# A change to a kernel

A Trainium2 kernel in raw Bass. Each change is traced through the code before it is run; then its result is given, and at the end why.

## The inputs

The reference program's inputs, by name, type and shape:

~~~text
x: float32 [4, 64, 128, 128]
L0_conv_w_qkv: float32 [128, 64]
L0_conv_gamma1: float32 [128]
L0_conv_beta1: float32 [128]
L0_conv_pos_relative: float32 [16, 255]
L0_conv_gate_qr: float32 [1]
L0_conv_gate_kr: float32 [1]
L0_conv_gate_v_pos: float32 [1]
L0_conv_gate_v: float32 [1]
L0_conv_gamma_att: float32 [24]
L0_conv_beta_att: float32 [24]
L0_conv_gamma_v: float32 [16]
L0_conv_beta_v: float32 [16]
L1_conv_weight: float32 [64, 64, 3, 3]
L1_conv_pg_weight: float32 [27, 64, 3, 3]
L1_conv_pg_bias: float32 [27]
L2_conv_weight_loc: float32 [64, 64, 3, 3]
L2_conv_weight_L: float32 [64, 64, 9, 9]
L2_conv_bias_loc: float32 [64]
L2_conv_bias_ro: float32 [64]
L2_conv_eps_w: float32 [64, 64, 9]
L2_conv_eps_b: float32 [64]
L3_conv_W1: float32 [64, 64]
L3_conv_b1: float32 [64]
L3_conv_W2: float32 [576, 64]
L3_conv_b2: float32 [576]
L3_conv_alpha: float32 []
~~~

## The kernel

This version passes the check below. Parts that the changes do not touch are left out, as marked.

~~~python
import concourse.bass as bass
from concourse import mybir
from contextlib import ExitStack
import numpy as np
F32 = mybir.dt.float32
BF16 = mybir.dt.bfloat16
I32 = mybir.dt.int32
ALU = mybir.AluOpType
ACT = mybir.ActivationFunctionType
AX = mybir.AxisListType
B, C, H, W = 4, 64, 128, 128
HW = H * W
HALF = H // 2
HEADS, QK, VD = 8, 4, 8
O2 = 128
KK = 9
STEPS = 5
NSEQ = 8
# ... lines 19 to 23 left out
V_GV, V_BV, V_PGB, V_BLOC, V_BRO, V_EPSB, V_B1, V_B2, V_ALPHA, V_W, V_EPS, NVEC = 12, 14, 16, 17, 18, 19, 20, 21, 30, 31, 32, 33
class Steps:
    def __init__(self, eng, sem, start=0):
        self.eng, self.sem, self.start, self.n = eng, sem, start, 0
# ... lines 28 to 35 left out
class Env:
    def __init__(self, nc, ctx):
        self.nc, self.ctx, self.count, self.of_layer = nc, ctx, 0, []
    def sem(self, name):
        self.count += 1
        self.of_layer.append(self.nc.alloc_semaphore(f"{name}_{self.count}"))
        return self.of_layer[-1]
# ... lines 43 to 49 left out
    def sb(self, name, shape, dt=F32):
        return self.ctx.enter_context(self.nc.sbuf_tensor(name, shape, dt))
def load_constants(env, const_dram):
    nc = env.nc
    loaded = env.loaded = env.ctx.enter_context(nc.semaphore("const_loaded"))
    env.loads = 16 * len(const_dram)
# ... lines 56 to 63 left out
    here, stated, link = env.sem("half_loaded0"), env.sem("half_stated"), env.sem("stats_chain")
# ... lines 65 to 90 left out
def group_norm(env, layer):
    nc = env.nc
    moments, summed, var_ready, rooted, link = (env.sem(n) for n in ("gn_moments", "gn_summed", "gn_var", "gn_root", "gn_chain"))
    with (
        nc.sbuf_tensor(f"gn_t{layer}", [128, 4, B], F32) as t,
        nc.psum_tensor(f"gn_p{layer}", [128, 2 * B], F32) as ps,
# ... lines 97 to 123 left out
def qkv_stats(env, x):
    nc = env.nc
    N = 2048
# ... lines 127 to 129 left out
    normed, projected, rectified, stated, link, rooted = (
        env.sem(n) for n in ("x_normed", "qkv_projected", "qkv_rectified", "qkv_stated", "qkv_chain", "qkv_root"))
    kept = env.sem("stats_kept")
    with (
# ... lines 134 to 138 left out
        nc.psum_tensor("qs_p", [128, 2, N], F32) as ps,
# ... lines 140 to 200 left out
def attention_stats(env, x, posrev, v_dram):
# ... lines 202 to 206 left out
        env.sem(n) for n in ("pos_loaded", "pos_grams", "pos_kept", "bc_made", "bc_kept", "ones_set"))
    staged, projected, evacuated, affine, grammed, used, v_scaled, v_stored, link, plink = (
        env.sem(n) for n in ("group_staged", "group_projected", "group_evacuated", "qk_affine", "grammed", "grams_used",
                             "v_affine", "v_stored", "grams_chain", "v_chain"))
    v_ready = env.sem("v_evacuated")
    v_stored1 = env.sem("v_stored1")
    with ExitStack() as m:
# ... lines 214 to 225 left out
        py = m.enter_context(nc.psum_tensor("as_py", [128, 2, 512], F32))
        pg = m.enter_context(nc.psum_tensor("as_pg", [128, 2, 512], F32))
        pb = m.enter_context(nc.psum_tensor("as_pb", [128, 2, 512], F32))
# ... lines 229 to 291 left out
        def _(pe):
# ... lines 293 to 297 left out
            for r in range(8):
# ... lines 299 to 303 left out
                for a in range(8):
                    for j in range(4):
                        p = 4 * (a0 + a) + j
                        w = pt[:, 4 * qk:4 * qk + 4, :, 127 - p].rearrange("p c h -> p (c h)")
                        nc.tensor.matmul(pb[32 * j:32 * j + 32, r % 2, 33 * a:33 * a + 32], w, w, start=True, stop=True,
                                         tile_position=(0, 32 * j))
                        last = nc.tensor.matmul(pb[32 * j:32 * j + 32, r % 2, 33 * a + 32:33 * a + 33], w, one[:, :],
                                                start=True, stop=True, tile_position=(0, 32 * j))
                last.then_inc(tables_made, 1)
            with pe.Fori(0, B * PER) as v:
                for s in range(2):
                    for k in range(2):
# ... lines 316 to 319 left out
                        for n in range(4):
                            last = nc.tensor.matmul(py[:, k, 128 * n:128 * n + 128], xw[:, s, k, n, :], env.wqkv[:, :],
                                                    start=True, stop=True)
                        last.then_inc(projected, 1)
                    for k in range(2):
                        pe.wait_ge(affine, v * 4 + 2 * s + k + 1)
                        pe.wait_ge(used, v * 2 + s)
                        for n in range(4):
                            for q in range(2):
                                y = yt[:, s, k, n, 33 * q:33 * q + 33]
                                last = nc.tensor.matmul(pg[32 * n:32 * n + 32, k, 64 * q:64 * q + 33], y[:, 0:32], y,
# ... lines 331 to 391 left out
def attention_scales(env):
    nc = env.nc
    summed, var_ready, rooted, const_ready, const_made, link = (
        env.sem(n) for n in ("mom_summed", "att_var", "att_root", "att_const", "att_const_bc", "att_chain"))
    count = float(B * W * H * H)
    with ExitStack() as m:
        t = m.enter_context(nc.sbuf_tensor("sc_t", [128, 8, 3], F32))
        ps = m.enter_context(nc.psum_tensor("sc_p", [128, 512], F32))
# ... lines 400 to 445 left out
def split_qk(env, x, y1, y2):
    nc = env.nc
    N = 8 * H
    PER = W // 16
    img = [env.sem("image_loaded0"), env.sem("image_loaded1")]
    staged, projected, rectified, scaled, high, rest, middle, low = (
        env.sem(n) for n in ("sp_staged", "sp_projected", "sp_rectified", "sp_scaled", "sp_high", "sp_rest", "sp_middle", "sp_low"))
    stored = [env.sem("parts_stored0"), env.sem("parts_stored1")]
    with ExitStack() as m:
# ... lines 455 to 461 left out
        ps = m.enter_context(nc.psum_tensor("sp_ps", [128, 2, N], F32))
# ... lines 463 to 514 left out
        def _(pe):
            with pe.Fori(0, B * PER) as v:
                for s in range(2):
                    pe.wait_ge(staged, 2 * v + s + 1)
                    pe.wait_ge(rectified, 2 * v)
                    for n in range(2):
                        last = nc.tensor.matmul(ps[:, s, 512 * n:512 * n + 512], env.wqkv[:, :],
# ... lines 522 to 544 left out
def attention(env, posrev, y1, y2, v_dram, av_d, den_d, vp_d):
    nc = env.nc
    N = NSEQ * H
# ... lines 548 to 550 left out
    stored = [env.sem("block_stored0"), env.sem("block_stored1")]
# ... lines 552 to 557 left out
    GROUPS = ((0, 3), (24, 2), (40, 1))
    with ExitStack() as m:
# ... lines 560 to 562 left out
        X = sb("at_x", [128, 2, NH, H])
# ... lines 564 to 568 left out
        pr = sb("at_pr", [48, 255])
# ... lines 570 to 577 left out
        rows = lambda y, t0, nt, r0, c: y[t0:t0 + nt, r0:r0 + c * HEADS, :]
        @block.sync
        def _(sp):
# ... lines 581 to 587 left out
            def load(k, s):
                px = bass.ds(k * N, N)
                for g, (r0, nt) in enumerate(GROUPS):
                    sp.dma_start(a[r0:r0 + 8 * nt, s, :, :],
                                 y2[0:nt, :, px].rearrange("t (r h) f -> (t r) h f", h=HEADS)).then_inc(arrived[s], 16)
                    q0 = 64 + r0 // 2
                    sp.dma_start(a[q0:q0 + 4 * nt, s, :, :],
                                 y1[0, 0:nt, :, px].rearrange("t (r h) f -> (t r) h f", h=HEADS)).then_inc(arrived[s], 16)
                    for e in range(nt):
                        sp.dma_start(kb[q0 + 4 * e:q0 + 4 * e + 4, s, :, :],
                                     y1[1, g, :, px].rearrange("(r h) f -> r h f", h=HEADS)).then_inc(arrived[s], 16)
# ... lines 599 to 603 left out
            def store(k, s):
                sp.wait_ge(av_out, 4 * k + 4)
                sp.wait_ge(vp_out, 4 * k + 4)
                for j in range(4):
                    src = o1[32 * j:32 * j + 9, s, :, :]
                    every4 = lambda d: d.rearrange("r (a f) p -> r a f p", f=4)[:, :, j, :]
                    sp.dma_start(every4(av_d[bass.ds(k, 1)].rearrange("o c h n p -> (o c) (h n) p")), src[0:8]
                                 ).then_inc(stored[s], 16)
                    sp.dma_start(every4(den_d[bass.ds(k, 1)].rearrange("o h n p -> o (h n) p")), src[8:9]
                                 ).then_inc(stored[s], 16)
                    sp.dma_start(vp_d[bass.ds(k, 1)].rearrange("o c h n p -> (o c) (h n) p")[:, :, 32 * j:32 * j + 32],
                                 o2[32 * j:32 * j + 8, s, :, :]).then_inc(stored[s], 16)
# ... lines 616 to 644 left out
        def _(pe):
            def qk(k, s, q, ts):
                for t in ts:
# ... lines 648 to 653 left out
                    for e in range(4):
                        nh = 16 * q + 4 * t + e
                        c = slice((nh % NSEQ) * H, (nh % NSEQ) * H + H)
                        last = nc.tensor.matmul(pq[:, t % 2, 128 * e:128 * e + 128], kb[64:88, s, nh // NSEQ, c],
# ... lines 658 to 663 left out
            def transposed(k, s, q, t):
# ... lines 665 to 671 left out
                for e in range(4):
                    nh = 16 * q + 4 * t + e
                    last = nc.tensor.transpose(ptt[:, t % 2, 128 * e:128 * e + 128], X[:, s, nh, :], env.ident[:, :])
# ... lines 675 to 681 left out
            def spread(k, s, q, t):
# ... lines 683 to 688 left out
                for e in range(4):
                    last = nc.tensor.matmul(ptt[:, t % 2, 128 * e:128 * e + 128],
# ... lines 691 to 693 left out
            def times_v(k, s, q, t, prev):
# ... lines 695 to 699 left out
                for j in range(4):
                    nh = 16 * q + 4 * t + j
                    at = ((nh % NSEQ) * HEADS + nh // NSEQ) * 9
                    last = nc.tensor.matmul(pvv[32 * j:32 * j + 9, 0, 128 * t:128 * t + 128], vt[:, s, at:at + 9],
# ... lines 704 to 706 left out
            def times_vpos(k, s, f, prev):
# ... lines 708 to 712 left out
                for i in range(8):
                    for j in range(4):
                        p = 32 * j + 8 * f + i
                        last = nc.tensor.matmul(pvv[32 * j:32 * j + 8, 0, 64 * i:64 * i + 64], pv[:, :, 127 - p],
                                                X[:, s, :, p], start=True, stop=True, tile_position=(0, 32 * j))
                last.then_inc(vp_done, 1)
            def relative(k, s, r):
# ... lines 720 to 724 left out
                for i in range(8):
                    p = 8 * r + i
                    last = nc.tensor.matmul(prr[:, r % 2, 64 * i:64 * i + 64], rel[:, 127 - p:255 - p],
# ... lines 728 to 876 left out
def normalise_attention(env, av_d, den_d, vp_d, zav_d, zvp_d):
    nc = env.nc
    N = 2 * NSEQ * H
    PER = 4
    loaded = [env.sem("nz_loaded0"), env.sem("nz_loaded1")]
    stored = [env.sem("nz_stored0"), env.sem("nz_stored1")]
    den_in, turned, den_out = env.sem("sums_loaded"), env.sem("sums_inverted"), env.sem("sums_stored")
    av_ready, vp_ready, stated, kept, link = (
        env.sem(n) for n in ("nz_av", "nz_vp", "nz_stated", "nz_kept", "nz_chain"))
    summed, var_ready, rooted = env.sem("z_summed"), env.sem("z_var"), env.sem("z_root")
    with ExitStack() as m:
        sb = lambda n, s, d=F32: m.enter_context(nc.sbuf_tensor(n, s, d))
        av, vp, den = sb("nz_av", [128, 2, N]), sb("nz_vp", [128, 2, N]), sb("nz_den", [128, 2, N])
        inv = sb("nz_inv", [128, B, NSEQ * H])
# ... lines 891 to 893 left out
        ps = m.enter_context(nc.psum_tensor("nz_ps", [128, 512], F32))
        block = m.enter_context(nc.Block())
        def load(eng, b, i, s):
            for half in range(2):
                for e in range(2):
                    k = b * 16 + half * 8 + i * 2 + e
                    dst = lambda d: d[64 * half:64 * half + 64, s, e * 1024:e * 1024 + 1024]
                    src = lambda d: d[bass.ds(k, 1)].rearrange("o c h n p -> (o h) c (n p)")
                    eng.dma_start(dst(av), src(av_d)).then_inc(loaded[s], 16)
                    eng.dma_start(dst(vp), src(vp_d)).then_inc(loaded[s], 16)
                    eng.dma_start(dst(den), den_d[bass.ds(k, 1)].rearrange("o h n p -> (o h) (n p)")
                                  .rearrange("h (c f) -> h c f", c=1).broadcast_to([HEADS, VD, NSEQ * H])).then_inc(loaded[s], 16)
# ... lines 906 to 984 left out
def add_attention(env, x, zav_d, zvp_d, x1):
# ... lines 986 to 988 left out
    stored = [env.sem("aa_stored0"), env.sem("aa_stored1")]
    scaled, mixed, summed, stated, aggregated, kept = (
        env.sem(n) for n in ("aa_scaled", "aa_mixed", "aa_summed", "aa_stated", "aa_aggr", "aa_kept"))
    with ExitStack() as m:
# ... lines 993 to 998 left out
        def _(sp):
            def load(b, s):
                for z, d in ((za, zav_d), (zp, zvp_d)):
                    sp.dma_start(z[:, s, :, :], d.rearrange("b s r w p -> b (s r) w p")[bass.ds(b, 1), :, :, P * s:P * s + P]
                                 .rearrange("o r w p -> (o r) w p")).then_inc(loaded[s], 16)
                for half in range(2):
                    sp.dma_start(xs[64 * half:64 * half + 64, s, :, :],
                                 x[bass.ds(b, 1), :, P * s:P * s + P, 64 * half:64 * half + 64].rearrange("o c h w -> (o c) h w")
                                 ).then_inc(loaded[s], 16)
# ... lines 1008 to 1050 left out
def load_padded(sp, xp, x, b, sem, read=None):
# ... lines 1052 to 1063 left out
    for p0, p1, r0, r1 in ((0, 128, 1, H), (0, 64, H, H + 1), (64, 128, 0, 1)):
        v = xp[p0:p1, r0:r1, 1:W + 1]
        c.add(nc.vector.tensor_scalar(v, v, env.gsc[p0:p1, bass.ds(b, 1)], env.gsh[p0:p1, bass.ds(b, 1)], ALU.mult, ALU.add))
def convolve(nc, out, weights, xp, row, steps=None):
    for i in range(6):
        ky, kx = i // 3 * 2, i % 3
        last = nc.tensor.matmul(out, weights[:, i, :], xp[:, bass.ds(row + ky, 4), kx:kx + W], start=(i == 0), stop=(i == 5))
    return last
def deformable(env, x1, pgw, dcw, table, x2):
    nc = env.nc
    G = H // 4
    x_in, wl, cleared, link, normed = (env.sem(n) for n in ("xp_loaded", "dcw_loaded", "borders_cleared", "dc_chain", "xp_normed"))
    xt_done, xt_out, t_stored, z_stored = (env.sem(n) for n in ("xt_done", "xt_out", "table_stored", "table_zeroed"))
    conv_done, conv_out, prt_done, mask_out, idx_ready = (
        env.sem(n) for n in ("offsets_done", "offsets_out", "offsets_turned", "mask_out", "indices_ready"))
# ... lines 1079 to 1081 left out
    st_out, o_done, o_out = (env.sem(n) for n in ("samples_out", "group_done", "group_out"))
    raw_in = [env.sem("raw_loaded0"), env.sem("raw_loaded1")]
# ... lines 1084 to 1086 left out
    with ExitStack() as m:
# ... lines 1088 to 1111 left out
        ps = m.enter_context(nc.psum_tensor("dc_ps", [128, 5, 512], F32))
        block = m.enter_context(nc.Block())
        def pairs(eng, b, params, consume, begin=lambda b: None):
# ... lines 1115 to 1126 left out
        def _(sp):
# ... lines 1128 to 1138 left out
            def begin(b):
                if b:
                    sp.wait_ge(conv_done, b * G)
                sp.dma_start(xp[0:64, 1:H + 1, 1:W + 1], x1[b]).then_inc(x_in, 16)
                sp.dma_start(xp[64:128, 0:H, 1:W + 1], x1[b]).then_inc(x_in, 16)
# ... lines 1144 to 1150 left out
            for b in range(B):
                load_raw = lambda g, s: sp.dma_start(
                    raw[:, s, :], x1.rearrange("b c h w -> b c (h w)")[bass.ds(b, 1), :, bass.ds(g * 512, 512)]
                    .rearrange("o c f -> (o c) f")).then_inc(raw_in[s], 16)
                def params(g, s):
                    load_raw(g, s)
                def consume(g, s):
                    sp.wait_ge(o_out, b * G + g + 1)
# ... lines 1159 to 1182 left out
        def _(act):
# ... lines 1184 to 1192 left out
            for b in range(B):
                def params(g, s):
# ... lines 1195 to 1197 left out
                    nc.scalar.activation(off[0:32, :], pc[:, :], ACT.Identity, bias=env.vecs[0:32, V_PGB:V_PGB + 1]).then_inc(conv_out, 1)
# ... lines 1199 to 1209 left out
        def _(pe):
            pe.wait_ge(wl, 32)
            def begin(b):
                pe.wait_ge(normed, b + 1)
# ... lines 1214 to 1224 left out
            for b in range(B):
# ... lines 1226 to 1235 left out
                def consume(g, s):
# ... lines 1237 to 1245 left out
                    pe.wait_ge(o_out, n)
# ... lines 1247 to 1252 left out
        def _(dve):
# ... lines 1254 to 1270 left out
            def begin(b):
# ... lines 1272 to 1275 left out
                nc.vector.tensor_scalar(base[:, :, :, :], base0[:, :, :, :], 1.0, None, ALU.mult).then_inc(normed, 1)
                dve.wait_ge(normed, b + 1)
                assert c.n == PROLOGUE
            begin(0)
            for b in range(B):
# ... lines 1281 to 1308 left out
                def consume(g, s):
# ... lines 1310 to 1328 left out
                    dve.wait_ge(raw_in[s], (n - s) * 8 + 16)
                    dve.wait_ge(out_st[s], (n - s) * 8)
                    nc.vector.tensor_tensor(xo[:, s, :], po[:, :], raw[:, s, :], ALU.add).then_inc(o_out, 1)
                    dve.wait_ge(o_out, n + 1)
# ... lines 1333 to 1347 left out
def bayes_weights(env, ins, wst, bias):
    nc = env.nc
    loaded, e_ready, e_done, l_done, link = (env.sem(n) for n in ("bw_loaded", "bw_abs", "bw_exp", "bw_ln", "bw_chain"))
    with (
# ... lines 1352 to 1354 left out
        nc.sbuf_tensor("bw_low", [128, KK, KK], F32) as low,
# ... lines 1356 to 1359 left out
    ):
        N = C * KK
        @block.sync
        def _(sp):
            for dst, src in ((L[:, :, :, :], ins["l2_L"]), (loc[:, :, :], ins["l2_loc"]), (eps[:, :, :], ins["l2_eps"]),
                             (low[:, :, :], ins["lower"])):
                sp.dma_start(dst, src).then_inc(loaded, 16)
        @block.scalar
        def _(act):
            act.wait_ge(e_ready, 1)
            nc.scalar.activation(e[:, :], e[:, :], ACT.Exp, scale=-1.0).then_inc(e_done, 1)
# ... lines 1371 to 1373 left out
        def _(dve):
# ... lines 1375 to 1396 left out
            c.run(nc.vector.tensor_tensor(bias, d[:, N:N + 1], env.vecs[:, V_EPSB:V_EPSB + 1], ALU.mult))
            c.add(nc.vector.tensor_tensor(bias, bias, env.vecs[:, V_BLOC:V_BLOC + 1], ALU.add))
            c.run(nc.vector.tensor_tensor(acc[:, :, :], acc[:, :, :], d[:, 0:N].rearrange("p (o a) -> p o a", a=KK), ALU.add))
            c.add(nc.vector.memset(wst[64:128, 3:6, :], 0.0))
            for k in range(KK):
                ky, kx = k // 3, k % 3
                p = slice(64 * (ky % 2), 64 * (ky % 2) + 64)
                c.add(nc.vector.tensor_copy(wst[p, ky // 2 * 3 + kx, :], acc[p, :, k]))
            c.wait()
def convolution(env, ins, x2, x3):
# ... lines 1407 to 1409 left out
    normed, link, conv_done, o_out, stated, kept = (
        env.sem(n) for n in ("cv_x_normed", "cv_chain", "cv_done", "cv_out", "x3_stated", "x3_kept"))
    cleared = env.sem("cv_cleared")
    raw_in = [env.sem("cv_raw_loaded0"), env.sem("cv_raw_loaded1")]
    out_st = [env.sem("x3_stored0"), env.sem("x3_stored1")]
    with ExitStack() as m:
# ... lines 1416 to 1426 left out
        def ahead(eng, load, store):
            load(0, 0)
            with eng.Fori(0, G // 2 - 1) as i:
                load(2 * i + 1, 1)
                store(2 * i, 0)
                load(2 * i + 2, 0)
                store(2 * i + 1, 1)
            load(G - 1, 1)
            store(G - 2, 0)
            store(G - 1, 1)
        @block.sync
        def _(sp):
            def load_image(b):
                sp.wait_ge(cleared, 1)
                sp.dma_start(padded[b % 2][0:64, 1:H + 1, 1:W + 1], x2[b]).then_inc(x_in[b % 2], 16)
                sp.dma_start(padded[b % 2][64:128, 0:H, 1:W + 1], x2[b]).then_inc(x_in[b % 2], 16)
            load_image(0)
            for b in range(B):
# ... lines 1445 to 1448 left out
                def load(g, s):
                    sp.dma_start(raw[:, s, :], flat(x2, b, g)).then_inc(raw_in[s], 16)
                def store(g, s):
                    sp.wait_ge(o_out, b * G + g + 1)
                    sp.dma_start(flat(x3, b, g), xo[:, s, :]).then_inc(out_st[s], 16)
                ahead(sp, load, store)
# ... lines 1455 to 1457 left out
        def _(act):
            act.wait_ge(cleared, 1)
            for b in range(B):
                act.wait_ge(x_in[b % 2], 32 * (b // 2) + 32)
                for p0, p1, r0, r1 in ((0, 128, 1, H), (0, 64, H, H + 1), (64, 128, 0, 1)):
                    v = padded[b % 2][p0:p1, r0:r1, 1:W + 1]
                    nc.scalar.activation(v, v, ACT.Identity, scale=env.gsc[p0:p1, b:b + 1], bias=env.gsh[p0:p1, b:b + 1]
                                         ).then_inc(normed, 1)
        @block.tensor
        def _(pe):
            for b in range(B):
                with pe.Fori(0, G // 2) as i:
                    pe.wait_ge(normed, 3 * b + 3)
                    for s in range(2):
                        pe.wait_ge(o_out, b * G + 2 * i)
                        convolve(nc, po[:, s, :], wst, padded[b % 2], 8 * i + 4 * s).then_inc(conv_done, 1)
        @block.vector
        def _(dve):
            c = Steps(dve, link)
# ... lines 1477 to 1480 left out
            with dve.Fori(0, B) as b:
                with dve.Fori(0, G // 2) as i:
                    for s in range(2):
                        n = b * G + 2 * i + s
                        dve.wait_ge(conv_done, n + 1)
                        dve.wait_ge(raw_in[s], (n - s) * 8 + 16)
                        dve.wait_ge(out_st[s], (n - s) * 8)
                        nc.vector.scalar_tensor_tensor(out=xo[:, s, :], in0=po[:, s, :], scalar=bias[0:64, 0:1], in1=raw[:, s, :],
                                                       op0=ALU.add, op1=ALU.add).then_inc(o_out, 1)
                        dve.wait_ge(kept, n)
                        dve.wait_ge(o_out, n + 1)
                        nc.vector.bn_stats(now[:, s, :], xo[:, s, :]).then_inc(stated, 1)
                        dve.wait_ge(stated, n + 1)
                        nc.vector.tensor_scalar(st[:, :, :].rearrange("p b f -> p (b f)")[:, bass.ds(n * 6, 6)], now[:, s, :],
                                                1.0, None, ALU.mult).then_inc(kept, 1)
            dve.wait_ge(kept, B * G)
            full_moments(env, c, st)
def dynamic_filters(env, ins, x3, out):
# ... lines 1499 to 1505 stand in the diff
    ROWS = CH * R
# ... lines 1507 to 1516 stand in the diff
        "norm_done", "norm_logged", "inverse_seeded", "seed_checked", "chunk_scaled", "chunk_refined", "rows_moved",
        "last_step_added", "df_out"))
    negated = env.sem("alpha_negated")
    with ExitStack() as m:
        sb = lambda n, s, d=F32: m.enter_context(nc.sbuf_tensor(n, s, d))
        h = sb("df_h", [128, H + 2, PW])
        w1, wp, ws = sb("df_w1", [128, 128]), sb("df_wp", [128, 3, 128]), sb("df_ws", [128, 3, 128])
        pair = sb("df_pair", [128, 64])
        t = sb("df_t", [128, 2, N])
        inv, alpha = sb("df_inv", [128, CH, N]), sb("df_alpha", [128, 1])
        pr, sq = sb("df_pr", [128, RING, N]), sb("df_sq", [128, RING, N])
        yr, nr = sb("df_y", [128, 2, CH, N]), sb("df_n", [128, 2, CH, N])
        ro, yo = sb("df_raw", [128, CH, N]), sb("df_o", [128, CH, N])
        p1 = m.enter_context(nc.psum_tensor("df_p1", [128, N], F32))
        py = m.enter_context(nc.psum_tensor("df_py", [128, N], F32))
        pn = m.enter_context(nc.psum_tensor("df_pn", [128, N], F32))
        pk = m.enter_context(nc.psum_tensor("df_pk", [128, BANKS, N], F32))
        block = m.enter_context(nc.Block())
        rows = lambda n: n.rearrange("p (r w) -> p r w", w=W)
        top = lambda n: GROUPS[n // CH][2] * ROWS + n % CH * R
        centre = lambda n: h[:, top(n) + 1:top(n) + 1 + R:2, 1:W + 1]
        alternate = lambda x, b, g, s: x[b].rearrange("c (r two) w -> c r two w", two=2)[:, g * ROWS // 2:(g + 1) * ROWS // 2, s, :]
        def shifted(n, k):
            y = top(n) + (k % 2 if k < 6 else 2)
            kx = k // 2 if k < 6 else k - 6
# ... lines 1542 to 1557 stand in the diff
                sp.dma_start(h[64:128, y:y + ROWS:2, 1:W + 1], h[0:64, y + 1:y + 1 + ROWS:2, 1:W + 1]).then_inc(copied[g], 16)
            sp.wait_ge(link, 3)
            for g in range(GR):
                load(0, g)
# ... lines 1562 to 1593 stand in the diff
                    pe.wait_ge(normed, b * GR + g + 1)
                nc.tensor.matmul(p1[:, :], w1[:, :], centre(n), start=True, stop=True).then_inc(hidden, 1)
            def tap(n, k):
                j = KK * n + k
                if k == 0:
                    pe.wait_ge(active, n + 1)
                if j >= BANKS:
                    pe.wait_ge(squared, j - BANKS + 1)
                if k < 6:
                    p = slice(64 * (k % 2), 64 * (k % 2) + 64)
                    nc.tensor.matmul(pk[:, j % BANKS, :], wp[p, k // 2, :], t[p, n % 2, :], start=True, stop=True,
                                     tile_position=(64 * (k % 2), 0)).then_inc(tapped, 1)
                else:
                    nc.tensor.matmul(pk[:, j % BANKS, :], ws[:, k - 6, :], t[:, n % 2, :], start=True, stop=True).then_inc(tapped, 1)
            def sums(n):
                pe.wait_ge(product, KK * n + KK)
                if n:
                    pe.wait_ge(yjoined, n)
                for k in range(6):
# ... lines 1613 to 1621 stand in the diff
                    pe.wait_ge(njoined, n)
                for s in range(2):
                    last = nc.tensor.matmul(pn[64 * s:64 * s + 64, :], pair[:, :], sq[:, (KK * n + s) % RING, :], start=True, stop=True,
                                            tile_position=(0, 64 * s))
                last.then_inc(nsummed, 1)
            pe.wait_ge(w_in, 64)
            hid(0)
            for n in range(NC):
                for k in range(6):
                    tap(n, k)
                if n:
                    sums(n - 1)
                if n + 1 < NC:
# ... lines 1635 to 1637 left out
            sums(NC - 1)
        @block.scalar
        def _(act):
            for dst, src in ((w1[:, :], ins["l3_w1"]), (wp[:, :, :], ins["l3_wp"]), (ws[:, :, :], ins["l3_ws"]), (pair[:, :], ins["pair"])):
                act.dma_start(dst, src).then_inc(w_in, 16)
            def norm(b, g):
                act.wait_ge(x_in[g], 32 * (b + 1))
                v = h[:, g * ROWS + 1:(g + 1) * ROWS + 1:2, 1:W + 1]
                nc.scalar.activation(v, v, ACT.Identity, scale=env.gsc[:, b:b + 1], bias=env.gsh[:, b:b + 1]).then_inc(normed, 1)
            def gelu(n):
                act.wait_ge(hidden, n + 1)
                if n >= 2:
                    act.wait_ge(tapped, KK * (n - 1))
                nc.scalar.activation(t[:, n % 2, :], p1[:, :], ACT.Gelu, bias=env.vecs[:, V_B1:V_B1 + 1]).then_inc(active, 1)
            def square(n, k):
                j = KK * n + k
                if k == 0 and n >= 2:
                    act.wait_ge(njoined, n - 1)
                if k == 6 and n:
                    act.wait_ge(nsummed, n)
                act.wait_ge(product, j + 1)
                bias = V_B2 + (k // 2 if k < 6 else k - 3)
                nc.scalar.activation(sq[:, j % RING, :], pk[:, j % BANKS, :], ACT.Square, bias=env.vecs[:, bias:bias + 1]
                                     ).then_inc(squared, 1)
            def root(q, i):
                act.wait_ge(njoined, CH * q + 2 * i + 2)
                n = nr[:, q % 2, 2 * i:2 * i + 2, :]
                nc.scalar.activation(n, n, ACT.Sqrt).then_inc(rooted, 1)
# ... lines 1666 to 1673 stand in the diff
                act.wait_ge(logged, 2 * q + i + 1)
                n = inv[:, 2 * i:2 * i + 2, :]
                nc.scalar.activation(n, n, ACT.Exp, scale=-1.0).then_inc(seeded, 1)
            act.wait_ge(env.loaded, env.loads)
            for g in range(GR):
                norm(0, g)
            gelu(0)
            for n in range(NC):
                q, c = n // CH, n % CH
                for k in range(KK):
                    square(n, k)
                    if k == 5 and n + 1 < NC:
# ... lines 1686 to 1692 left out
                    if q >= 2 and (c, k) == (3, 2):
                        b, step, g = GROUPS[q - 2]
                        if step == STEPS - 1 and b + 1 < B:
                            norm(b + 1, g)
            for stage in (root, log, seed):
                for i in range(2):
                    stage(Q - 1, i)
        @block.gpsimd
        def _(pool):
            def add(n, into, other, earlier=0):
                pool.wait_ge(squared, KK * n + other + 1)
                if earlier:
# ... lines 1705 to 1738 stand in the diff
            nc.vector.memset(h[0:64, 0:1, 1:W + 1], 0.0).then_inc(link, 1)
            nc.vector.memset(h[64:128, H:H + 1, 1:W + 1], 0.0).then_inc(link, 1)
            dve.wait_ge(link, 3)
# ... lines 1742 to 1785 stand in the diff
            for n in range(NC):
                q, c = n // CH, n % CH
                b, step, g = GROUPS[q]
                for k in range(KK):
                    j = KK * n + k
                    if k == 0:
                        dve.wait_ge(copied[g], 32 * (b * STEPS + step + 1))
                        if c == 0 and g:
                            dve.wait_ge(copied[g - 1], 32 * (b * STEPS + step + 1))
                    if k == 6 and c == CH - 1 and g + 1 < GR:
                        dve.wait_ge(copied[g + 1], 32 * (b * STEPS + step + 1))
                    dve.wait_ge(tapped, j + 1)
                    bias = V_B2 + (k // 2 if k < 6 else k - 3)
# ... lines 1799 to 1823 stand in the diff
        env.vecs = env.sb("vecs", [128, NVEC])
        env.mv = env.sb("mv", [128, B, 2])
        env.gsc = env.sb("gsc", [128, B])
        env.gsh = env.sb("gsh", [128, B])
        env.gavg = env.sb("gavg", [128, 128])
        env.ident = env.sb("ident", [128, 128])
        env.headsum = env.sb("headsum", [128, 128])
        env.same_head = env.sb("same_head", [128, 33])
        env.wqkv = env.sb("wqkv", [64, O2])
        env.s1 = env.sb("s1", [128, 1])
        env.t1 = env.sb("t1", [128, 1])
        env.tmp = env.sb("tmp", [128, 16])
        env.mom = env.sb("mom", [128, 3, 2])
        env.hconst = env.sb("hconst", [128, HEADS])
        env.alpha = env.sb("alpha", [64, 2])
        env.ab = env.sb("ab", [64, 4])
        env.vavg = env.sb("vavg", [128, 128])
        env.zc = env.sb("zc", [128, 3])
        env.coef = env.sb("coef", [128, 3])
        load_constants(env, [(env.vecs[:, :], ins["vecs"]), (env.gavg[:, :], ins["gavg"]), (env.ident[:, :], ins["ident"]),
# ... lines 1844 to 1849 left out
        v_dram = nc.dram_tensor("v_t", (B, W // 4, H, 4 * HEADS * 9), F32, kind="Internal").ap()
# ... lines 1851 to 1858 left out
        zav_d = nc.dram_tensor("zav_d", (B, 2, 64, W // 2, H), F32, kind="Internal").ap()
        zvp_d = nc.dram_tensor("zvp_d", (B, 2, 64, W // 2, H), F32, kind="Internal").ap()
        x1 = nc.dram_tensor("x1", (B, C, H, W), F32, kind="Internal").ap()
# ... lines 1862 to 1866 left out
        x2 = nc.dram_tensor("x2", (B, C, H, W), F32, kind="Internal").ap()
# ... lines 1868 to 1870 left out
        x3 = nc.dram_tensor("x3", (B, C, H, W), F32, kind="Internal").ap()
        convolution(env, ins, x2, x3)
        group_norm(env, 3)
        dynamic_filters(env, ins, x3, out)
def layout(i):
# ... lines 1876 to 1879 left out
    vecs = np.zeros((128, NVEC), np.float32)
    vecs[:, V_GAMMA1] = f["L0_conv_gamma1"][order]
    vecs[:, V_BETA1] = f["L0_conv_beta1"][order]
    heads = np.arange(128) % 8
    chead = np.arange(128) % 64 // 8
    for j in range(3):
        vecs[:, V_GATT + j] = f["L0_conv_gamma_att"][8 * j + heads]
        vecs[:, V_BATT + j] = f["L0_conv_beta_att"][8 * j + heads]
    for j in range(2):
        vecs[:, V_GV + j] = f["L0_conv_gamma_v"][8 * j + chead]
        vecs[:, V_BV + j] = f["L0_conv_beta_v"][8 * j + chead]
    for v, n in ((V_GATEQ, "gate_qr"), (V_GATEK, "gate_kr"), (V_GATEV, "gate_v"), (V_GATEVP, "gate_v_pos")):
        vecs[:, v] = f["L0_conv_" + n][0]
    taps = np.array([*range(0, 18, 2), *range(1, 18, 2), *range(18, 27)])
    vecs[:27, V_PGB] = f["L1_conv_pg_bias"][taps]
    vecs[:, V_BLOC] = dup(f["L2_conv_bias_loc"])
    vecs[:, V_BRO] = dup(f["L2_conv_bias_ro"])
    vecs[:, V_EPSB] = dup(f["L2_conv_eps_b"])
    vecs[:, V_B1] = dup(f["L3_conv_b1"])
    tap = lambda k: f["L3_conv_b2"][k::9]
    for kx in range(3):
        vecs[:, V_B2 + kx] = np.concatenate([tap(kx), tap(3 + kx)])
        vecs[:, V_B2 + 3 + kx] = dup(tap(6 + kx))
    vecs[:, V_ALPHA] = f["L3_conv_alpha"]
    vecs[:, V_W] = np.arange(128)
    vecs[:, V_EPS] = 1e-6
# ... lines 1906 to 1911 left out
    a = {"x": f["x"], "vecs": vecs, "gavg": gavg, "ident": np.eye(128, dtype=np.float32), "headsum": headsum,
# ... lines 1913 to 1934 left out
    for s in range(2):
        half = slice(64 * s, 64 * s + 64)
# ... lines 1937 to 1955 left out
~~~

## The check

Each version is built for the chip and then run in the instruction-level simulator with its race detector on. The run must end, and the outputs must be finite and agree with the reference within bounds. A version can fail by a data race, a semaphore race, a deadlock, NaN or inf, wrong values, a read of memory that it has not written, or a refusal by the build. The simulator fills memory that was never written with NaN and refuses most reads of bytes that still belong to an earlier tile.

## Change 1, to the kernel above

~~~diff
--- before.py
+++ after.py
@@ -1499,7 +1499,7 @@
     nc = env.nc
     CH, GR, R = 4, 4, 8
     N = R // 2 * W
-    BANKS, RING = 5, 15
+    BANKS, RING, LAG = 5, 15, 6
     GROUPS = [(b, step, g) for b in range(B) for step in range(STEPS) for g in range(GR)]
     Q = len(GROUPS)
     NC = Q * CH
@@ -1507,10 +1507,11 @@
     UPDATED = (STEPS - 1) * GR
     x_in = [env.sem(f"df_x_loaded{g}") for g in range(GR)]
     copied = [env.sem(f"df_rows_copied{g}") for g in range(GR)]
-    w_in, normed, link, raw_in, stored = (env.sem(n) for n in (
-        "df_w_loaded", "df_normed", "df_chain", "df_raw_loaded", "df_stored"))
-    hidden, active, tapped, product, squared, nadded, sadded = (env.sem(n) for n in (
-        "hidden_done", "gelu_done", "tap_done", "product_done", "square_done", "squares_added", "singles_added"))
+    w_in, normed, link = (env.sem(n) for n in ("df_w_loaded", "df_normed", "df_chain"))
+    raw_in = [env.sem(f"df_raw_loaded{i}") for i in range(CH)]
+    stored = [env.sem(f"df_stored{i}") for i in range(CH)]
+    hidden, active, tapped, product, squared, nadded = (env.sem(n) for n in (
+        "hidden_done", "gelu_done", "tap_done", "product_done", "square_done", "squares_added"))
     ysummed, nsummed, yjoined, njoined = (env.sem(n) for n in (
         "products_summed", "squares_summed", "y_joined", "n_joined"))
     rooted, logged, seeded, checked, scaled, refined, moved, stepout, o_out = (env.sem(n) for n in (
@@ -1542,16 +1543,28 @@
             return h[:, y:y + R:2, kx:kx + W]
         def updates(b, step, g):
             return b * UPDATED + (step - 1) * GR + g + 1
+        def wait_update(eng, n):
+            b, step, g = GROUPS[n // CH]
+            if step < STEPS - 1:
+                eng.wait_ge(moved, CH * updates(b, step + 1, g) - CH + n % CH + 1)
+            else:
+                eng.wait_ge(stepout, CH * (b * GR + g) + n % CH + 1)
         @block.sync
         def _(sp):
             def load(b, g):
                 for s in range(2):
                     sp.dma_start(h[64 * s:64 * s + 64, g * ROWS + 1:(g + 1) * ROWS + 1:2, 1:W + 1], alternate(x3, b, g, s)
                                  ).then_inc(x_in[g], 16)
-            def load_raw(b, g):
-                for s in range(2):
-                    sp.dma_start(ro[64 * s:64 * s + 64, :, :].rearrange("p c (r w) -> p (c r) w", w=W), alternate(x3, b, g, s)
-                                 ).then_inc(raw_in, 16)
+            def piece(x, o):
+                b, g, i = o // (CH * GR), o // CH % GR, o % CH
+                return [(alternate(x, b, g, s)[:, R // 2 * i:R // 2 * i + R // 2, :], slice(64 * s, 64 * s + 64)) for s in range(2)]
+            def load_raw(o):
+                for src, p in piece(x3, o):
+                    sp.dma_start(rows(ro[p, o % CH, :]), src).then_inc(raw_in[o % CH], 16)
+            def store(o):
+                sp.wait_ge(o_out, o + 1)
+                for dst, p in piece(out, o):
+                    sp.dma_start(dst, rows(yo[p, o % CH, :])).then_inc(stored[o % CH], 16)
             def copy(g):
                 y = g * ROWS
                 sp.dma_start(h[0:64, y + 2:y + 2 + ROWS:2, 1:W + 1], h[64:128, y + 1:y + 1 + ROWS:2, 1:W + 1]).then_inc(copied[g], 16)
@@ -1562,32 +1575,37 @@
             for g in range(GR):
                 sp.wait_ge(normed, g + 1)
                 copy(g)
+            for o in range(CH):
+                load_raw(o)
             for b, step, g in GROUPS:
-                if step == STEPS - 2 and g == 0:
-                    load_raw(b, 0)
                 if step < STEPS - 1:
                     sp.wait_ge(moved, CH * updates(b, step + 1, g))
                     copy(g)
-                else:
+                    continue
+                for i in range(CH):
+                    o = CH * (b * GR + g) + i
+                    store(o)
+                    if o + CH < CH * B * GR:
+                        load_raw(o + CH)
+                    if i == 1 and g and b + 1 < B:
+                        sp.wait_ge(normed, (b + 1) * GR + g)
+                        copy(g - 1)
+                if b + 1 < B:
                     sp.wait_ge(stepout, CH * (b * GR + g + 1))
-                    if b + 1 < B:
-                        load(b + 1, g)
-                    sp.wait_ge(o_out, CH * (b * GR + g + 1))
-                    for s in range(2):
-                        sp.dma_start(alternate(out, b, g, s), yo[64 * s:64 * s + 64, :, :].rearrange("p c (r w) -> p (c r) w", w=W)
-                                     ).then_inc(stored, 16)
-                    if g + 1 < GR:
-                        load_raw(b, g + 1)
-                    if b + 1 < B:
-                        sp.wait_ge(normed, (b + 1) * GR + g + 1)
+                    load(b + 1, g)
+                    if g == GR - 1:
+                        sp.wait_ge(normed, (b + 2) * GR)
                         copy(g)
-            sp.wait_ge(stored, 32 * B * GR)
+            for i in range(CH):
+                sp.wait_ge(stored[i], 32 * B * GR)
         @block.tensor
         def _(pe):
             def hid(n):
                 b, step, g = GROUPS[n // CH]
                 if n:
                     pe.wait_ge(active, n)
+                if n >= LAG + 1:
+                    wait_update(pe, n - LAG - 1)
                 if step:
                     pe.wait_ge(moved, CH * updates(b, step, g))
                 else:
@@ -1613,9 +1631,10 @@
                     s = k % 2
                     nc.tensor.matmul(py[64 * s:64 * s + 64, :], pair[:, :], pr[:, (KK * n + k) % RING, :], start=(k < 2), stop=False,
                                      tile_position=(0, 64 * s))
-                for s in range(2):
-                    last = nc.tensor.matmul(py[64 * s:64 * s + 64, :], env.ident[:, 64 * s:64 * s + 64],
-                                            pr[:, (KK * n + 8) % RING, :], start=False, stop=True, tile_position=(0, 64 * s))
+                for k in range(6, KK):
+                    for s in range(2):
+                        last = nc.tensor.matmul(py[64 * s:64 * s + 64, :], env.ident[:, 64 * s:64 * s + 64],
+                                                pr[:, (KK * n + k) % RING, :], start=False, stop=(k == KK - 1), tile_position=(0, 64 * s))
                 last.then_inc(ysummed, 1)
                 pe.wait_ge(nadded, 6 * n + 4)
                 if n:
@@ -1666,8 +1685,8 @@
             def log(q, i):
                 act.wait_ge(rooted, 2 * q + i + 1)
                 if q:
+                    act.wait_ge(checked, CH * (q - 1) + 2 * i + 2)
                     act.wait_ge(scaled, CH * (q - 1) + 2 * i + 2)
-                    act.wait_ge(checked, CH * (q - 1) + 2 * i + 2)
                 nc.scalar.activation(inv[:, 2 * i:2 * i + 2, :], nr[:, q % 2, 2 * i:2 * i + 2, :], ACT.Ln,
                                      bias=env.vecs[:, V_EPS:V_EPS + 1]).then_inc(logged, 1)
             def seed(q, i):
@@ -1705,34 +1724,23 @@
                     pool.wait_ge(nadded, 6 * n + earlier)
                 a = sq[:, (KK * n + into) % RING, :]
                 nc.gpsimd.tensor_tensor(a, a, sq[:, (KK * n + other) % RING, :], ALU.add).then_inc(nadded, 1)
-            def singles(n):
-                pool.wait_ge(product, KK * n + 8)
-                a = pr[:, (KK * n + 6) % RING, :]
-                nc.gpsimd.tensor_tensor(a, a, pr[:, (KK * n + 7) % RING, :], ALU.add).then_inc(sadded, 1)
-            def scale(q, i):
+            def scale(n):
+                q, i = n // CH, n % CH
                 pool.wait_ge(seeded, 2 * q + i // 2 + 1)
-                pool.wait_ge(yjoined, CH * q + i + 1)
+                pool.wait_ge(yjoined, n + 1)
                 y = yr[:, q % 2, i, :]
                 nc.gpsimd.tensor_tensor(y, y, inv[:, i, :], ALU.mult).then_inc(scaled, 1)
             for n in range(NC):
-                q, c = n // CH, n % CH
                 add(n, 0, 2)
                 add(n, 1, 3)
-                if q and c == 2:
-                    scale(q - 1, 1)
                 add(n, 0, 4, 1)
                 add(n, 1, 5, 2)
-                if q and c == 2:
-                    scale(q - 1, 2)
-                singles(n)
+                if n >= LAG - 1:
+                    scale(n - LAG + 1)
                 add(n, 6, 7)
-                if q and c == 2:
-                    scale(q - 1, 3)
                 add(n, 6, 8, 5)
-                if q and c == 1:
-                    scale(q - 1, 0)
-            for i in range(CH):
-                scale(Q - 1, i)
+            for n in range(NC - LAG + 1, NC):
+                scale(n)
         @block.vector
         def _(dve):
             nc.vector.memset(h[:, :, 0:PW:PW - 1], 0.0).then_inc(link, 1)
@@ -1742,44 +1750,42 @@
             def join(n):
                 q, c = n // CH, n % CH
                 dve.wait_ge(ysummed, n + 1)
-                dve.wait_ge(sadded, n + 1)
-                nc.vector.tensor_tensor(yr[:, q % 2, c, :], py[:, :], pr[:, (KK * n + 6) % RING, :], ALU.add).then_inc(yjoined, 1)
+                nc.vector.tensor_scalar(yr[:, q % 2, c, :], py[:, :], 1.0, None, ALU.mult).then_inc(yjoined, 1)
                 dve.wait_ge(nsummed, n + 1)
                 dve.wait_ge(nadded, 6 * n + 6)
                 nc.vector.tensor_tensor(nr[:, q % 2, c, :], pn[:, :], sq[:, (KK * n + 6) % RING, :], ALU.add).then_inc(njoined, 1)
-            def check(q, i):
-                n = nr[:, q % 2, i, :]
+            def check(n):
+                q, i = n // CH, n % CH
                 dve.wait_ge(seeded, 2 * q + i // 2 + 1)
-                nc.vector.scalar_tensor_tensor(out=n, in0=n, scalar=env.vecs[:, V_EPS:V_EPS + 1], in1=inv[:, i, :],
+                dve.wait_ge(active, min(n + LAG + 1, NC))
+                if n:
+                    wait_update(dve, n - 1)
+                nc.vector.scalar_tensor_tensor(out=p1[:, :], in0=nr[:, q % 2, i, :], scalar=env.vecs[:, V_EPS:V_EPS + 1], in1=inv[:, i, :],
                                                op0=ALU.add, op1=ALU.mult).then_inc(checked, 1)
-            def refine(q, i):
-                y = yr[:, q % 2, i, :]
-                dve.wait_ge(checked, CH * q + i + 1)
-                dve.wait_ge(scaled, CH * q + i + 1)
-                nc.vector.scalar_tensor_tensor(out=y, in0=nr[:, q % 2, i, :], scalar=-2.0, in1=y, op0=ALU.add, op1=ALU.mult
-                                               ).then_inc(refined, 1)
-            def update(q, i):
-                b, step, g = GROUPS[q]
-                n = CH * q + i
+            def refine(n):
+                dve.wait_ge(checked, n + 1)
+                dve.wait_ge(scaled, n + 1)
+                nc.vector.scalar_tensor_tensor(out=p1[:, :], in0=p1[:, :], scalar=-2.0, in1=yr[:, n // CH % 2, n % CH, :],
+                                               op0=ALU.add, op1=ALU.mult).then_inc(refined, 1)
+            def update(n):
+                b, step, g = GROUPS[n // CH]
                 dve.wait_ge(refined, n + 1)
-                y = rows(yr[:, q % 2, i, :])
                 if step < STEPS - 1:
-                    nc.vector.scalar_tensor_tensor(out=centre(n), in0=y, scalar=alpha[:, 0:1], in1=centre(n), op0=ALU.mult, op1=ALU.add
-                                                   ).then_inc(moved, 1)
+                    nc.vector.scalar_tensor_tensor(out=centre(n), in0=rows(p1[:, :]), scalar=alpha[:, 0:1], in1=centre(n),
+                                                   op0=ALU.mult, op1=ALU.add).then_inc(moved, 1)
                 else:
-                    o = CH * (b * GR + g) + i
+                    o = CH * (b * GR + g) + n % CH
                     if o >= CH:
-                        dve.wait_ge(stored, 32 * (o // CH))
-                    nc.vector.scalar_tensor_tensor(out=rows(yo[:, i, :]), in0=y, scalar=alpha[:, 0:1], in1=centre(n), op0=ALU.mult, op1=ALU.add
-                                                   ).then_inc(stepout, 1)
-            def residual(q, i):
-                b, step, g = GROUPS[q]
-                o = CH * (b * GR + g) + i
-                dve.wait_ge(raw_in, 32 * (o // CH + 1))
-                dve.wait_ge(stepout, o + 1)
-                nc.vector.tensor_tensor(yo[:, i, :], yo[:, i, :], ro[:, i, :], ALU.add).then_inc(o_out, 1)
-            CHECK = {(1, 6): 0, (1, 8): 1, (2, 1): 2, (2, 3): 3}
-            REFINE = {(2, 5): 0, (2, 7): 1, (3, 1): 2, (3, 3): 3}
+                        dve.wait_ge(stored[o % CH], 32 * (o // CH))
+                    nc.vector.scalar_tensor_tensor(out=rows(yo[:, o % CH, :]), in0=rows(p1[:, :]), scalar=alpha[:, 0:1], in1=centre(n),
+                                                   op0=ALU.mult, op1=ALU.add).then_inc(stepout, 1)
+            def residual(n):
+                b, step, g = GROUPS[n // CH]
+                if step == STEPS - 1:
+                    o = CH * (b * GR + g) + n % CH
+                    dve.wait_ge(raw_in[o % CH], 32 * (o // CH + 1))
+                    dve.wait_ge(stepout, o + 1)
+                    nc.vector.tensor_tensor(yo[:, o % CH, :], yo[:, o % CH, :], ro[:, o % CH, :], ALU.add).then_inc(o_out, 1)
             dve.wait_ge(env.loaded, env.loads)
             nc.vector.tensor_scalar(alpha[:, :], env.vecs[:, V_ALPHA:V_ALPHA + 1], -1.0, None, ALU.mult).then_inc(negated, 1)
             dve.wait_ge(negated, 1)
@@ -1799,25 +1805,14 @@
                     nc.vector.scalar_tensor_tensor(out=rows(pr[:, j % RING, :]), in0=rows(pk[:, j % BANKS, :]),
                                                    scalar=env.vecs[:, bias:bias + 1], in1=shifted(n, k), op0=ALU.add, op1=ALU.mult
                                                    ).then_inc(product, 1)
-                    if q >= 2 and c == 0 and k < CH:
-                        update(q - 2, k)
-                    if q >= 2 and c == 0 and 4 <= k < 4 + CH and GROUPS[q - 2][1] == STEPS - 1:
-                        residual(q - 2, k - 4)
+                    if n >= LAG and k < 4:
+                        (check, refine, update, residual)[k](n - LAG)
                     if k == 5 and n:
                         join(n - 1)
-                    if q and (c, k) in CHECK:
-                        check(q - 1, CHECK[c, k])
-                    if q and (c, k) in REFINE:
-                        refine(q - 1, REFINE[c, k])
             join(NC - 1)
-            for i in range(CH):
-                check(Q - 1, i)
-                refine(Q - 1, i)
-            for q in (Q - 2, Q - 1):
-                for i in range(CH):
-                    update(q, i)
-                for i in range(CH):
-                    residual(q, i)
+            for n in range(NC - LAG, NC):
+                for stage in (check, refine, update, residual):
+                    stage(n)
 def program(nc, ins, out):
     with ExitStack() as ctx:
         env = Env(nc, ctx)
~~~

### Trace

1. The hunks in order.
- Constants: `LAG` = 6 is added.
- Semaphores: `raw_in` and `stored` become four each, and `sadded` goes.
- Helpers: `wait_update` is new.
- SP: per-chunk `piece`, `load_raw` and `store`; next-image copies are moved.
- PE: `hid` gains a wait, and `sums` feeds taps 6 to 8 through `env.ident` into `py`.
- ACT: two waits in `log` are swapped.
- Pool: `singles` is gone, and `scale(n)` runs per chunk.
- DVE: `join` copies `py`; `check`, `refine` and `update` go through PSUM `p1` and run at lag 6.

2. Names and counts. GROUPS has 4·5·4 = 80 entries, so NC = 320. The function holds about 39 semaphores, five more than before. Every printed use of `sadded` is removed. ACT lines 1686 to 1692 are left out, so the exact slots of root, log and seed are unseen.

3. Does `wait_update` name the right count? UPDATED = 16. For b=0, step=0, g=0, chunk 0: `updates(0,1,0)` = 1, giving 4−4+0+1 = 1. For chunk 7: updates = 2, giving 8−4+3+1 = 8. For b=1, step 0, g=0, i=0: 4·17−3 = 65, after 64 moves in image 0. The last-step branch counts 4(b·4+g)+i+1. Updates are issued in n order, so both counts match.

4. Is `p1` free of overlap between PE, ACT and DVE? `check(m)` runs at n=m+6, k=0 and waits `active` ≥ m+7, so gelu(m+6) has read p1. hid(m+7) waits `wait_update(pe, m)`.
- First trip: check(0) waits active 7; hid(7) waits moved 1.
- Middle: check(100) waits active 107; hid(107) waits update 100.
- Last: check(314..319) wait active 320, and no hid remains.

`check(n)` also waits update(n−1), refine waits `checked`, and update waits `refined`. hid(n) still waits active n. The bank never sees two engines at once, by these waits.

5. Can that handshake close a cycle? PE issues hid(n+1) in trip n after taps 0 to 5 (the call itself is in left-out lines) and needs update(n−6), which DVE issues after product (n,2). That needs tap (n,2), already issued, and gelu(n), issued on ACT in trip n−1. refine(n−6) needs scale(n−6), in Pool trip n−1, before its add(6,7). ACT's square(n,0) needs njoined n−1, made at DVE (n−1,5). No edge returns to hid(n+1).

6. Are the operands legal? check reads SBUF nr, inv and vecs, and writes fp32 PSUM. refine reads p1 and SBUF yr. update reads p1 and SBUF centre. Each has at most one PSUM tensor input, as the Trainium skill's PSUM page requires, and the output dtype is 4-byte. `rows(p1)` is [128,4,128], matching centre. p1, py, pn and pk take 1+1+1+5 = 8 banks, unchanged.

7. Are the values the same? Old: nr := (nr+eps)·inv, then y := (nr−2)·y. New: the same products, held in p1. For y, the old code had pair sums of k<6, ident on 8, plus pr6+pr7 in join. Now ident covers 6, 7 and 8. `start=(k<2)` opens each 64-partition half once; the halves are different quadrants, so neither clears the other. `stop` falls on k=8.

8. The pr ring has 15 slots. Product (n,6) overwrites (n−1,0); join(n−1) at k=5 waited ysummed n. Product (n,0) overwrites (n−2,3); join(n−2) came in the trip before. PE now reads slots 6 and 7 directly. `pe.wait_ge(product, KK * n + KK)` covers all nine writes, and ysummed rides on the last matmul.

9. The nr, yr and inv slots. join(m+8) comes at n=m+9, k=5, rewriting what check(m) and refine(m) read at m+6: earlier on DVE and covered by update(m)'s wait on `refined`, and they waited seeded and scaled. log(q,i) overwrites inv after `checked` and `scaled` 4(q−1)+2i+2; the swap of two waits loses neither. check no longer alters nr, and log sees the root.

10. Is log(q,1) reachable? It needs check(4q−1), at DVE trip 4q+5, k=0, and scale(4q−1), in Pool trip 4q+4 after squares 0 to 5. root(q,1) itself needs join(4q+3) at DVE (4q+4,5). If the unseen log slot lies after gelu at k=5 of trip 4q+4, everything it needs can progress: product (4q+5,0) needs only square (4q+4,4). A slot before that square 5 would stall, but the printed lines do not show one.

The old `check` table demanded seed 0 by about (1,6) and seed 1 by about (2,1). The new Pool asks for them at c=1 before add(6,7) and at c=3. At c=1 the blocked Pool holds only adds that join needs at the next chunk, so ACT can still reach its seed.

11. Pool. scale(n−5) starts at n=5 with 0; the loop ends with 314, and the tail covers 315 to 319. The `nadded` order is unchanged, six per n, so `6n+4` and `earlier` values hold.

12. Per-chunk DMAs. `piece` takes alternate rows 4i to 4i+3, [64,4,128], against `rows(ro[p, i, :])` [64,4,128]. For g=1, i=2, s=0 that is image rows 48, 50, 52, 54, and centre starts at top = 48. Initial loads cover o=0..3. load_raw(o+4) follows `wait_ge(o_out, o+1)`, so residual(o) has read the slot. update(o) waits stored[i] ≥ 32(o//4), exactly all earlier stores. The final wait is 32·16 = 512 per slot, for sixteen stores of two DMAs. No increment of one slot can overlap an earlier unwaited generation.

13. The h image change. load(b+1,g) follows all four stepouts. The group's last chunk is updated at trip 4q+9, while group g+1's chunk 0 read at 4q+4. norm(b+1,g) comes at block q+2, c=3, trip 4q+11. SP's copy(g−1) waits normed 4(b+1)+g, which is norm(b+1,g−1), at trip 4q+7. store(chunk 1) also needs residual at trip 4q+7.

With q3 as the last group, copy(0) comes near 4q3−1 and is needed at 4q3+4. copy(1) comes near 4q3+3, needed at 4q3+7. copy(2) comes near 4q3+7, needed at 4q3+11. copy(3) comes near 4q3+11, needed at 4q3+15. Each precedes its DVE wait, and SP's next duty, moved for (b+1,0,0), is at 4q3+13. No deadlock follows.

14. update(m) at m+6 follows the reads by m+1 on the same engine, and its wait on `refined` covers them. copy(g) waits update(4q+3) at 4q+9, after group g+1's chunk 0, which reads row 32(g+1). The order stands. The next hid of the same rows waits moved for the whole group.

15. DVE tail: check, refine, update, residual for 314..319. log(79,1) needs check(315), which precedes check(316), the first to need seeds of group 79. log(79,0) needs check(313), issued in the loop at trip 319. The tail drains.

16. Weighing. No fault was found. The riskiest new access is `p1` as DVE scratch between gelu(m+6) and hid(m+7). It is closed by `dve.wait_ge(active, min(n + LAG + 1, NC))` and `wait_update(pe, n - LAG - 1)`. The remaining doubt is deadlock through the unseen ACT slots. The forecast is that it passes.

Verdict before the run: it passes the check (chance of passing: 86 in 100).

### Result

The version passed the check. It also gave the right result on a Trainium2 chip.

## Why change 1 passed

A near version failed with a semaphore race:

~~~text
SemaphoreRace: DVE (I-44746) waits for semaphore $141 df_stored_191 >= 32, which can be met by SP (I-14231) (incremented it to 16), SP (I-14232) (incremented it to 32) and also by SP (I-14246) (incremented it to 112), SP (I-14247) (incremented it to 128): on hardware the wait may pass after either.
~~~

From that version to this one:

~~~diff
--- before.py
+++ after.py
@@ -1508,6 +1508,7 @@
     x_in = [env.sem(f"df_x_loaded{g}") for g in range(GR)]
     copied = [env.sem(f"df_rows_copied{g}") for g in range(GR)]
-    w_in, normed, link, raw_in, stored = (env.sem(n) for n in (
-        "df_w_loaded", "df_normed", "df_chain", "df_raw_loaded", "df_stored"))
+    w_in, normed, link = (env.sem(n) for n in ("df_w_loaded", "df_normed", "df_chain"))
+    raw_in = [env.sem(f"df_raw_loaded{i}") for i in range(CH)]
+    stored = [env.sem(f"df_stored{i}") for i in range(CH)]
     hidden, active, tapped, product, squared, nadded = (env.sem(n) for n in (
         "hidden_done", "gelu_done", "tap_done", "product_done", "square_done", "squares_added"))
@@ -1560,9 +1561,9 @@
             def load_raw(o):
                 for src, p in piece(x3, o):
-                    sp.dma_start(rows(ro[p, o % CH, :]), src).then_inc(raw_in, 16)
+                    sp.dma_start(rows(ro[p, o % CH, :]), src).then_inc(raw_in[o % CH], 16)
             def store(o):
                 sp.wait_ge(o_out, o + 1)
                 for dst, p in piece(out, o):
-                    sp.dma_start(dst, rows(yo[p, o % CH, :])).then_inc(stored, 16)
+                    sp.dma_start(dst, rows(yo[p, o % CH, :])).then_inc(stored[o % CH], 16)
             def copy(g):
                 y = g * ROWS
@@ -1596,5 +1597,6 @@
                         sp.wait_ge(normed, (b + 2) * GR)
                         copy(g)
-            sp.wait_ge(stored, 32 * CH * B * GR)
+            for i in range(CH):
+                sp.wait_ge(stored[i], 32 * B * GR)
         @block.tensor
         def _(pe):
@@ -1775,5 +1777,5 @@
                     o = CH * (b * GR + g) + n % CH
                     if o >= CH:
-                        dve.wait_ge(stored, 32 * (o - CH + 1))
+                        dve.wait_ge(stored[o % CH], 32 * (o // CH))
                     nc.vector.scalar_tensor_tensor(out=rows(yo[:, o % CH, :]), in0=rows(p1[:, :]), scalar=alpha[:, 0:1], in1=centre(n),
                                                    op0=ALU.mult, op1=ALU.add).then_inc(stepout, 1)
@@ -1782,5 +1784,5 @@
                 if step == STEPS - 1:
                     o = CH * (b * GR + g) + n % CH
-                    dve.wait_ge(raw_in, 32 * (o + 1))
+                    dve.wait_ge(raw_in[o % CH], 32 * (o // CH + 1))
                     dve.wait_ge(stepout, o + 1)
                     nc.vector.tensor_tensor(yo[:, o % CH, :], yo[:, o % CH, :], ro[:, o % CH, :], ALU.add).then_inc(o_out, 1)
~~~

The easiest place to break was the reuse of a `yo` slot. `update` waits `stored[o % CH] >= 32 * (o // CH)`. The next store on that semaphore needs `o_out`, which `residual` raises only after that update. So each semaphore has only one store's two DMAs outstanding, and the wait asks for their full 32.

The near version used a single `stored` and waited `32 * (o - CH + 1)`, which is 32 at o = 4. Stores 0 to 3 can all be in flight by then. The message names increments to 16 and 32, which are store 0's, and to 112 and 128, which by count are store 3's. The DMA page gives the rule: DMAs finish independently on up to 16 engines, and two in flight on one semaphore can fill each other's count. Four semaphores remove this.

`raw_in` is split in the same way. `load_raw(o + CH)` follows `wait_ge(o_out, o + 1)`, hence residual(o)'s wait. The near run does not report `raw_in`.

The other risk, `p1` as scratch, is held by `dve.wait_ge(active, min(n + LAG + 1, NC))` before `check` and by `wait_update(pe, n - LAG - 1)` before `hid`. Removing either was not run.

The trace in hindsight. Step 12 decided it: it paired each slot's stores and loads with `o_out`, the order the near version's shared count lacked. Step 4 closed `p1`.

Step 10 is false in "needs only square (4q+4,4)". Tap (4q+5,0) also waits `active` ≥ 4q+6, and `sums(4q+3)` stands before it on PE. The step assumed that gelu had run, so its conclusion survives.

Step 12 says "centre starts at top = 48". `top` is 48, but `centre` starts at h row 49, which holds image row 48, so the match stands.

Step 5 rested on the left-out `hid` call, and step 10 on the unseen ACT slots. The pass settles the deadlock doubt in the simulator, and the chip run gave the right result.

To carry over. When a store or load of a whole group is cut into several DMAs in flight, check that each partial wait counts a semaphore on which every increment it does not count is ordered after the wait or after the increments it counts.
